# A change to a kernel

A Trainium2 kernel in Tile for eight cores. Each change is traced through the code before it is run; then its result is given, and at the end why.

## The inputs

From the reference program:

~~~python
kernel_name = 'mk_hybrid_d1_jaxref_r8_c76305'
~~~

The reference program's inputs, by name, type and shape, before any split over the cores:

~~~text
L0_attn_a_x: bfloat16 [4, 1024, 128]
L0_attn_a_Wq: bfloat16 [128, 128]
L0_attn_a_bq: bfloat16 [128]
L0_attn_a_Wk: bfloat16 [128, 128]
L0_attn_a_bk: bfloat16 [128]
L0_attn_a_Wv: bfloat16 [128, 128]
L0_attn_a_bv: bfloat16 [128]
L0_attn_a_Wo: bfloat16 [128, 128]
L0_attn_a_bo: bfloat16 [128]
L0_attn_a_layerscale: bfloat16 [128]
L0_attn_b_Wq: bfloat16 [128, 1024]
L0_attn_b_Wk: bfloat16 [128, 1024]
L0_attn_b_Wv: bfloat16 [128, 1024]
L0_attn_b_Wo: bfloat16 [1024, 128]
L0_ffn_ln_g: bfloat16 [128]
L0_ffn_ln_b: bfloat16 [128]
L0_ffn_router_w: bfloat16 [128, 8]
L0_ffn_eg: bfloat16 [8, 128]
L0_ffn_eb: bfloat16 [8, 128]
L0_ffn_W1: bfloat16 [8, 128, 512]
L0_ffn_b1: bfloat16 [8, 512]
L0_ffn_W2: bfloat16 [8, 128, 512]
L0_ffn_b2: bfloat16 [8, 512]
L0_ffn_Wo: bfloat16 [8, 512, 128]
L0_ffn_bo: bfloat16 [8, 128]
~~~

## The kernel

This version passes the check below.

~~~python
import math
import concourse.bass as bass
import concourse.tile as tile
import concourse.dve_ops as dops
from concourse import mybir
F32 = mybir.dt.float32
BF = mybir.dt.bfloat16
FP16 = mybir.dt.float16
ALU = mybir.AluOpType
ACT = mybir.ActivationFunctionType
AX = mybir.AxisListType
PSUM = bass.MemoryType.PSUM
EPS = 1e-5
def input_shard_spec():
    return {"L0_attn_a_x": (("core_a", "core_b"), None, None)}
class K:
    pass
def rsqrt(nc, c, out, var, n):
    nc.vector.tensor_scalar(out, var, EPS, None, ALU.add)
    nc.gpsimd.tensor_tensor(out, out, c.nhalf[:, 0:n], ALU.pow)
def stats(nc, pool, src, n, tag):
    st = pool.tile([128, n, 6], F32, name=f"st_{tag}", tag=f"st_{tag}")
    mv = pool.tile([128, n, 2], F32, name=f"mv_{tag}", tag=f"mv_{tag}")
    for i in range(n):
        nc.vector.bn_stats(st[:, i, :], src(i))
    for i in range(n):
        nc.vector.bn_aggr(mv[:, i, :], st[:, i, :])
    return mv
def ln_stats(nc, c, pool, src, n, tag):
    mv = stats(nc, pool, src, n, tag)
    rs = pool.tile([128, n], F32, name=f"rs_{tag}", tag=f"rs_{tag}")
    rsqrt(nc, c, rs[:], mv[:, :, 1], n)
    return mv, rs
def eye(nc, t, n=128):
    nc.gpsimd.memset(t, 0.0)
    nc.gpsimd.affine_select(out=t, in_=t, compare_op=ALU.not_equal, fill=1.0,
                            base=0, pattern=[[-1, n]], channel_multiplier=1)
def consts(nc, c, pool):
    c.idh = pool.tile([128, 128], FP16, name="idh")
    eye(nc, c.idh[:])
    c.cen = pool.tile([128, 128], FP16, name="cen")
    nc.vector.tensor_scalar(c.cen[:], c.idh[:], 1.0 / 128, None, ALU.subtract)
    c.nhalf = pool.tile([128, 16], F32, name="nhalf")
    nc.vector.memset(c.nhalf[:], -0.5)
    c.one = pool.tile([128, 16], F32, name="one")
    nc.vector.memset(c.one[:], 1.0)
    c.onesb = pool.tile([128, 128], BF, name="onesb")
    nc.vector.memset(c.onesb[:], 1.0)
def consts2(nc, c, pool):
    c.idb = pool.tile([128, 128], BF, name="idb")
    nc.gpsimd.tensor_copy(c.idb[:], c.idh[:])
    c.id32 = pool.tile([128, 128], F32, name="id32")
    nc.gpsimd.tensor_copy(c.id32[:], c.idh[:])
    c.ind = pool.tile([128, 16], BF, name="ind")
    nc.gpsimd.memset(c.ind[:], 1.0)
    nc.gpsimd.affine_select(out=c.ind[:], in_=c.ind[:], compare_op=ALU.is_ge, fill=0.0,
                            base=7, pattern=[[8, 16]], channel_multiplier=-1)
    c.m0 = pool.tile([128, 8, 16], F32, name="m0")
    nc.gpsimd.memset(c.m0[:], 1.0)
    nc.gpsimd.memset(c.m0[:, :, 0:1], 0.0)
    c.rr, c.d1 = [], []
    for k in range(2):
        c.rr.append(pool.tile([128, 8, 16], F32, name=f"rr{k}"))
        c.d1.append(pool.tile([128, 8, 16], F32, name=f"d1{k}"))
        nc.gpsimd.memset(c.rr[k][:], 0.0)
        nc.gpsimd.memset(c.d1[k][:], 0.0)
    c.sel = pool.tile([128, 8, 128], BF, name="sel")
    nc.gpsimd.tensor_copy(c.sel[:].rearrange("p g (j r) -> p (g j) r", r=8), c.idb[:, :, None].to_broadcast([128, 128, 8]))
def attn_a(tc, nc, c, ins, par, g):
    P = "L0_attn_a_"
    x = ins[P + "x"]
    with tc.tile_pool(name="aa", bufs=1) as p, tc.tile_pool(name="aaps", bufs=1, space=PSUM) as pp:
        xb = p.tile([128, 8, 128], BF, name="xb")
        W4 = p.tile([128, 4, 128], BF, name="W4")
        nc.sync.dma_start(out=xb[:, 0:4, :], in_=x[0, bass.ds(par * 512, 512), :].rearrange("(p i) d -> p i d", i=4))
        for j, n in enumerate(("Wq", "Wk", "Wv", "Wo")):
            nc.scalar.dma_start(out=W4[:, j, :], in_=ins[P + n][:, :])
        nc.sync.dma_start(out=xb[:, 4:8, :], in_=x[0, bass.ds((1 - par) * 512, 512), :].rearrange("(p i) d -> p i d", i=4))
        bcol = p.tile([128, 5], BF, name="bcol")
        for j, n in enumerate(("bq", "bk", "bv", "bo", "layerscale")):
            nc.sync.dma_start(out=bcol[:, j:j + 1], in_=ins[P + n][:, None])
        c.load_rest()
        sg = p.tile([128, 1], F32, name="sg")
        nc.scalar.activation(sg[:], c.one[:, 0:1], ACT.Sqrt)
        epst = p.tile([128, 1], F32, name="epst")
        nc.vector.memset(epst[:], EPS)
        nlog = p.tile([128, 1], F32, name="nlog")
        nc.vector.memset(nlog[:], -math.log(1024.0))
        ws = p.tile([128, 3], F32, name="ws")
        nc.vector.tensor_reduce(ws[:], W4[:, 0:3, :], AX.X, ALU.add)
        cv = p.tile([128, 3], F32, name="cv")
        nc.vector.tensor_sub(cv[:], bcol[:, 0:3], ws[:])
        nc.vector.tensor_scalar(cv[:], cv[:], 1.0 / 128, None, ALU.mult)
        b32 = p.tile([128, 2], F32, name="b32")
        nc.vector.tensor_copy(b32[:], bcol[:, 3:5])
        Wc = p.tile([128, 4, 128], FP16, name="Wc")
        for j in range(3):
            nc.vector.tensor_scalar(Wc[:, j, :], W4[:, j, :], cv[:, j:j + 1], None, ALU.add)
        nc.gpsimd.tensor_scalar(Wc[:, 3, :], W4[:, 3, :], b32[:, 1:2], None, ALU.mult)
        wps = pp.tile([128, 4, 128], F32, name="wps", tag="t2")
        for j in range(4):
            nc.tensor.matmul(wps[:, j, :], Wc[:, j, :], c.cen[:] if j < 2 else c.idh[:], start=True, stop=True)
        WT = p.tile([128, 4, 128], FP16, name="WT")
        nc.scalar.copy(WT[:], wps[:])
        st = p.tile([128, 8, 6], F32, name="st")
        mv = p.tile([128, 8, 2], F32, name="mv")
        rs = p.tile([128, 8], F32, name="rs")
        xn = p.tile([128, 8, 128], FP16, name="xn")
        xnT = p.tile([128, 8, 128], FP16, name="xnT")
        for h in range(2):
            for i in range(4 * h, 4 * h + 4):
                nc.vector.bn_stats(st[:, i, :], xb[:, i, :])
            for i in range(4 * h, 4 * h + 4):
                nc.vector.bn_aggr(mv[:, i, :], st[:, i, :])
            r = rs[:, 4 * h:4 * h + 4]
            nc.scalar.activation(r, mv[:, 4 * h:4 * h + 4, 1], ACT.Sqrt, bias=epst[:])
            nc.vector.reciprocal(r, r)
            for i in range(4 * h, 4 * h + 4):
                nc.vector.tensor_scalar(xn[:, i, :], xb[:, i, :], mv[:, i, 0:1], rs[:, i:i + 1], ALU.subtract, ALU.mult)
            tp = pp.tile([128, 4, 128], FP16, name="tp", tag=("t", "w2")[h])
            for i in range(4):
                nc.tensor.transpose(tp[:, i, :], xn[:, 4 * h + i, :], c.idh[:])
            nc.scalar.activation(xnT[:, 4 * h:4 * h + 4, :], tp[:], ACT.Identity, bias=c.one[:, 0:1])
        nc.scalar.activation(sg[:], rs[:, 4:5], ACT.Sigmoid)
        consts2(nc, c, g)
        dbo = p.tile([128, 128], FP16, name="dbo")
        nc.gpsimd.tensor_scalar(dbo[:], c.idh[:], b32[:, 0:1], b32[:, 1:2], ALU.mult, ALU.mult)
        qk = p.tile([128, 3, 512], FP16, name="qk")
        sq = p.tile([128, 3, 512], BF, name="sq")
        qps = pp.tile([128, 4, 128], F32, name="qps", tag="w", bufs=2)
        for i in range(4):
            nc.tensor.matmul(qps[:, i, :], xnT[:, i, :], WT[:, 0, :], start=True, stop=True)
        qt = p.tile([128, 4, 128], FP16, name="qt")
        nc.scalar.copy(qt[:], qps[:])
        qmv, qv = ln_stats(nc, c, p, lambda i: qps[:, i, :], 4, "q")
        qdg = p.tile([128, 4, 128], FP16, name="qdg")
        for i in range(4):
            nc.vector.tensor_scalar(qdg[:, i, :], c.idh[:], qv[:, i:i + 1], None, ALU.mult)
        v = p.tile([128, 8, 128], BF, name="v")
        kv = pp.tile([128, 8], F32, name="kv", tag="w3")
        rks = [p.tile([128, 4], F32, name=f"rk{h}") for h in range(2)]
        for h in range(2):
            kps = pp.tile([128, 512], F32, name="kps", tag="w", bufs=2)
            nc.tensor.matmul(kps[:], WT[:, 1, :], xnT[:, 4 * h:4 * h + 4, :], start=True, stop=True)
            nc.scalar.activation(sq[:, 1 + h, :], kps[:], ACT.Square)
            nc.vector.tensor_copy(qk[:, 1 + h, :], kps[:])
            for i in range(4):
                nc.tensor.matmul(kv[:, 4 * h + i:4 * h + i + 1], sq[:, 1 + h, i * 128:(i + 1) * 128], c.onesb[:, 0:1], start=True, stop=True)
            r = rks[h][:]
            nc.vector.tensor_scalar(r, kv[:, 4 * h:4 * h + 4], 128.0 * EPS, None, ALU.add)
            nc.gpsimd.tensor_tensor(r, r, c.nhalf[:, 0:4], ALU.pow)
        qT = pp.tile([128, 4, 128], F32, name="qT", tag="w2")
        for i in range(4):
            nc.tensor.matmul(qT[:, i, :], qt[:, i, :], qdg[:, i, :], start=True, stop=True)
        nc.vector.tensor_copy(qk[:, 0, :].rearrange("p (a b) -> p a b", a=4), qT[:])
        for h in range(2):
            vp = pp.tile([128, 4, 128], F32, name="vp", tag="t2")
            for i in range(4):
                nc.tensor.matmul(vp[:, i, :], xnT[:, 4 * h + i, :], WT[:, 2, :], start=True, stop=True)
            nc.scalar.copy(v[:, 4 * h:4 * h + 4, :], vp[:])
        at = p.tile([128, 8, 512], BF, name="at")
        oT = pp.tile([128, 512], F32, name="oT", tag="w2")
        bps = pp.tile([128, 128], F32, name="bps", tag="w3")
        nc.tensor.matmul(bps[:], c.onesb[:], dbo[:], start=True, stop=True)
        nc.vector.tensor_tensor(c.x1[:], xb[:, 0:4, :], bps[:, None, :].to_broadcast([128, 4, 128]), ALU.add)
        for k in range(8):
            s = pp.tile([128, 512], F32, name="s", tag="w", bufs=2)
            nc.tensor.matmul(s[:], qk[:, 1 + k // 4, (k % 4) * 128:(k % 4) * 128 + 128], qk[:, 0, :], start=True, stop=True)
            nc.scalar.activation(at[:, k, :], s[:], ACT.Sigmoid, bias=nlog[:], scale=rks[k // 4][:, k % 4:k % 4 + 1])
            nc.tensor.matmul(oT[:], v[:, k, :], at[:, k, :], start=(k == 0), stop=(k == 7))
        oTs = p.tile([128, 4, 128], BF, name="oTs")
        nc.vector.tensor_copy(oTs[:].rearrange("p a b -> p (a b)"), oT[:])
        pr = pp.tile([128, 4, 128], F32, name="pr", tag="t2")
        for i in range(4):
            nc.tensor.matmul(pr[:, i, :], oTs[:, i, :], WT[:, 3, :], start=True, stop=True)
        nc.vector.tensor_add(c.x1[:], c.x1[:], pr[:])
def ffn_dma(nc, c, ins, p, praw):
    P = "L0_ffn_"
    c.W1 = praw.tile([128, 8, 512], BF, name="W1")
    c.W2 = praw.tile([128, 8, 512], BF, name="W2")
    c.Wo = p.tile([128, 8, 4, 128], BF, name="Wo")
    c.e16 = p.tile([16, 128], BF, name="e16")
    nc.sync.dma_start(out=c.e16[0:8, :], in_=ins[P + "eg"][:, :])
    nc.sync.dma_start(out=c.e16[8:16, :], in_=ins[P + "eb"][:, :])
    c.b12 = p.tile([128, 2, 512], BF, name="b12")
    nc.vector.memset(c.b12[:], 0.0)
    nc.sync.dma_start(out=c.b12[0:8, 0, :], in_=ins[P + "b1"][:, :])
    nc.sync.dma_start(out=c.b12[0:8, 1, :], in_=ins[P + "b2"][:, :])
    for h in range(4):
        for t, n in ((c.W2, "W2"), (c.W1, "W1")):
            nc.sync.dma_start(out=t[:, 2 * h:2 * h + 2, :], in_=ins[P + n][2 * h:2 * h + 2].rearrange("e d h -> d e h"))
        if h == 0:
            c.rwb = p.tile([128, 8], BF, name="rwb")
            nc.sync.dma_start(out=c.rwb[:], in_=ins[P + "router_w"][:, :])
            c.gb = p.tile([1, 256], BF, name="gb")
            nc.sync.dma_start(out=c.gb[:, 0:128], in_=ins[P + "ln_g"][None, :])
            nc.sync.dma_start(out=c.gb[:, 128:256], in_=ins[P + "ln_b"][None, :])
    c.bo = p.tile([128, 128], BF, name="bo")
    nc.vector.memset(c.bo[:], 0.0)
    nc.sync.dma_start(out=c.bo[0:8, :], in_=ins[P + "bo"][:, :])
    for h in range(4):
        nc.sync.dma_start(out=c.Wo[:, 2 * h:2 * h + 2], in_=ins[P + "Wo"][2 * h:2 * h + 2].rearrange("e (p c) d -> p e c d", c=4))
def ffn_prep(nc, c, p, pp):
    c.rw = p.tile([128, 8], F32, name="rw")
    nc.gpsimd.tensor_copy(c.rw[:], c.rwb[:])
    c.lngb = p.tile([128, 2, 128], F32, name="lngb")
    gp = pp.tile([128, 256], F32, name="g", tag="h", bufs=6)
    nc.tensor.matmul(gp[:], c.onesb[0:1, :], c.gb[:], start=True, stop=True)
    nc.scalar.copy(c.lngb[:].rearrange("p a b -> p (a b)"), gp[:])
    t = pp.tile([128, 16], BF, name="tpe", tag="h", bufs=6)
    nc.tensor.transpose(t[:], c.e16[:], c.idb[0:16, 0:16])
    c.eT = p.tile([128, 16], F32, name="eT")
    nc.scalar.copy(c.eT[:], t[:])
    c.dT = p.tile([128, 8], F32, name="dT")
    nc.gpsimd.tensor_sub(c.dT[:], c.eT[:, 8:16], c.eT[:, 0:8])
    nc.gpsimd.tensor_scalar(c.dT[:], c.dT[:], 1.0 / 128, None, ALU.mult)
    c.b12s = p.tile([128, 2, 512], BF, name="b12s")
    nc.vector.tensor_scalar(c.b12s[:], c.b12[:], 1.0 / 128, None, ALU.mult)
    c.Wf = p.tile([128, 8, 2, 512], FP16, name="Wf")
def fold_weights(nc, c, p, pp):
    A = p.tile([128, 8, 128], FP16, name="A")
    for e in range(8):
        nc.gpsimd.tensor_scalar(A[:, e, :], c.idh[:], c.eT[:, e:e + 1], c.dT[:, e:e + 1], ALU.mult, ALU.add)
    for e in range(8):
        for j, W in ((1, c.W2), (0, c.W1)):
            w = pp.tile([128, 512], F32, name="wf", tag="h", bufs=6)
            nc.tensor.matmul(w[:], A[:, e, :], W[:, e, :], start=True, stop=False)
            nc.tensor.matmul(w[:], c.idb[:, e:e + 1].to_broadcast([128, 128]), c.b12s[:, j, :], start=False, stop=True)
            nc.scalar.copy(c.Wf[:, e, j, :], w[:])
def ffn(tc, nc, c, xin, xout, n, g):
    with tc.tile_pool(name=f"ff{n}", bufs=1) as p, tc.tile_pool(name=f"ffp{n}", bufs=1, space=PSUM) as pp:
        if n == 0:
            ffn_prep(nc, c, g, pp)
        mv = stats(nc, p, lambda i: xin[:, i, :], 4, "f0")
        r2 = p.tile([128, 4], F32, name="r2")
        nc.vector.tensor_scalar(r2[:], mv[:, :, 1], 1.0 + EPS, EPS * EPS, ALU.mult, ALU.add)
        nc.gpsimd.tensor_tensor(r2[:], r2[:], c.nhalf[:, 0:4], ALU.pow)
        xf = p.tile([128, 4, 128], F32, name="xf")
        for i in range(4):
            nc.vector.tensor_scalar(xf[:, i, :], xin[:, i, :], mv[:, i, 0:1], r2[:, i:i + 1], ALU.subtract, ALU.mult)
        nc.vector.tensor_mul(xf[:], xf[:], c.lngb[:, 0:1, :].to_broadcast([128, 4, 128]))
        nc.vector.tensor_add(xf[:], xf[:], c.lngb[:, 1:2, :].to_broadcast([128, 4, 128]))
        mv3, rs3 = ln_stats(nc, c, p, lambda i: xf[:, i, :], 4, "f3")
        xh = p.tile([128, 4, 128], FP16, name="xh")
        for i in range(4):
            nc.vector.tensor_scalar(xh[:, i, :], xf[:, i, :], mv3[:, i, 0:1], rs3[:, i:i + 1], ALU.subtract, ALU.mult)
        tp2 = pp.tile([128, 4, 128], FP16, name="tp2", tag="acc")
        for i in range(4):
            nc.tensor.transpose(tp2[:, i, :], xh[:, i, :], c.idh[:])
        xT = p.tile([128, 512], FP16, name="xT")
        nc.scalar.activation(xT[:].rearrange("p (a b) -> p a b", a=4), tp2[:], ACT.Identity, bias=c.one[:, 0:1])
        tp = pp.tile([128, 4, 128], F32, name="tp", tag="y")
        for i in range(4):
            nc.tensor.transpose(tp[:, i, :], xf[:, i, :], c.id32[:])
        xfT = p.tile([128, 4, 128], F32, name="xfT")
        nc.scalar.copy(xfT[:], tp[:])
        lgp = pp.tile([128, 4, 8], F32, name="lgp", tag="y")
        for i in range(4):
            nc.tensor.matmul(lgp[:, i, :], xfT[:, i, :], c.rw[:], start=True, stop=True)
        lg = p.tile([128, 4, 8], F32, name="lg")
        nc.vector.tensor_copy(lg[:], lgp[:])
        top = p.tile([128, 4, 8], F32, name="top")
        for i in range(4):
            nc.vector.max(top[:, i, :], lg[:, i, :])
        th = p.tile([128, 4], F32, name="th")
        g2 = p.tile([128, 4], F32, name="g2")
        nc.vector.tensor_sub(g2[:], top[:, :, 0], top[:, :, 1])
        nc.scalar.activation(th[:], g2[:], ACT.Tanh, scale=0.5)
        nc.vector.tensor_scalar(g2[:], th[:], -0.5, 0.5, ALU.mult, ALU.add)
        gate = p.tile([128, 4, 8], F32, name="gate")
        m1 = p.tile([128, 4, 8], F32, name="m1")
        bc = lambda t: t.to_broadcast([128, 4, 8])
        nc.vector.tensor_tensor(gate[:], lg[:], bc(top[:, :, 1:2]), ALU.is_ge)
        nc.vector.tensor_tensor(m1[:], lg[:], bc(top[:, :, 0:1]), ALU.is_ge)
        nc.vector.tensor_tensor(gate[:], gate[:], bc(g2[:, :, None]), ALU.mult)
        nc.vector.tensor_tensor(m1[:], m1[:], bc(th[:, :, None]), ALU.mult)
        nc.vector.tensor_add(gate[:], gate[:], m1[:])
        dg = p.tile([128, 8, 4, 128], FP16, name="dg")
        for e in range(8):
            nc.gpsimd.tensor_tensor(dg[:, e], c.idh[:, None, :].to_broadcast([128, 4, 128]),
                                    gate[:, :, e:e + 1].to_broadcast([128, 4, 128]), ALU.mult)
        if n == 0:
            fold_weights(nc, c, p, pp)
        acc = pp.tile([128, 4, 128], F32, name="acc", tag="acc")
        def second(e, hd):
            y = pp.tile([128, 4, 128], F32, name="y", tag="y")
            nc.tensor.matmul(y[:], c.idb[:, e:e + 1].to_broadcast([128, 128]), c.bo[:, None, :].to_broadcast([128, 4, 128]), start=True, stop=False, skip_group_check=True)
            for i in range(4):
                for k in range(4):
                    nc.tensor.matmul(y[:, i, :], hd[:, k, i * 128:(i + 1) * 128], c.Wo[:, e, k, :], start=False, stop=(k == 3), skip_group_check=True)
            yc = p.tile([128, 4, 128], FP16, name="yc", tag="yc", bufs=2)
            nc.vector.tensor_scalar(yc[:], y[:], 10000.0, -10000.0, ALU.min, ALU.max)
            return yc
        def gated(e, yc):
            for i in range(4):
                nc.tensor.matmul(acc[:, i, :], dg[:, e, i, :], yc[:, i, :], start=(e == 0 and i == 0), stop=(e == 7), skip_group_check=True)
        def layer1(st, j):
            e, kk = st // 2, st % 2
            ts = []
            for k in range(2):
                t = pp.tile([128, 512], F32, name=f"h{j}", tag="h", bufs=6)
                nc.tensor.matmul(t[:], c.Wf[:, e, j, :].rearrange("p (q k) -> p k q", k=4)[:, 2 * kk + k, :], xT[:], start=True, stop=True)
                ts.append(t)
            return ts
        def clipped(h2):
            cr = p.tile([128, 2, 512], FP16, name="cr", tag="cr", bufs=2)
            for k in range(2):
                nc.scalar.copy(cr[:, k, :], h2[k][:])
            cl = p.tile([128, 2, 512], FP16, name="cl", tag="cl", bufs=3)
            nc.vector.tensor_scalar(cl[:], cr[:], 20.0, -20.0, ALU.min, ALU.max)
            return cl
        cl = clipped(layer1(0, 1))
        hd, phd, yc = None, None, None
        for st in range(16):
            e, kk = st // 2, st % 2
            if kk == 0:
                phd, hd = hd, p.tile([128, 4, 512], FP16, name="hd", tag="hd", bufs=3)
            sl = p.tile([128, 2, 512], FP16, name="sl", tag="sl", bufs=3)
            nc.scalar.activation(sl[:], cl[:], ACT.Silu)
            if st < 15:
                cl = clipped(layer1(st + 1, 1))
            h1 = layer1(st, 0)
            for k in range(2):
                nc.vector.custom_op(dops.TENSOR_MUL_SAT, out=hd[:, 2 * kk + k, :], in0=h1[k][:], in1=sl[:, k, :], s0=10000.0, s1=-10000.0)
            if phd is not None:
                if kk == 0:
                    yc = second(e - 1, phd)
                else:
                    gated(e - 1, yc)
        prev = hd
        gated(7, second(7, prev))
        nc.vector.tensor_add(xout[:], xin[:], acc[:])
def weights_of(nc, c, pw, Mv, rL, rr, d1, tmp):
    nc.vector.tensor_tensor(rr[:, :, 0:15], Mv[:, :, 0:15], rL[:, :, 0:15], ALU.mult)
    nc.vector.tensor_copy(d1[:, :, 15], rL[:, :, 15])
    nc.vector.tensor_tensor_scan(tmp[:, ::-1], rr[:].rearrange("p a b -> p (a b)")[:, ::-1],
                                 d1[:].rearrange("p a b -> p (a b)")[:, ::-1], 0.0, ALU.mult, ALU.add)
def flash(tc, nc, c, p, KT, QT, V, oT, stat):
    ET = mybir.EngineType
    ND = {7: (6, 6)}
    with tc.tile_pool(name="abw", bufs=1) as pw, tc.tile_pool(name="abp1", bufs=1, space=PSUM) as pp, \
            tc.manual_schedule(engines={ET.PE, ET.Activation, ET.DVE, ET.Pool}):
        st = {}
        def S(i, t):
            if i >= 8:
                return
            if t == 0:
                st[i] = K()
                st[i].E = pw.tile([128, 2, 8, 512], BF, name="E", tag="E", bufs=3)
            s = pp.tile([128, 2, 512], F32, name="s", tag="s", bufs=2)
            for h in range(2):
                nc.tensor.matmul(s[:, h, :], KT[64 * h:64 * h + 64, i, t * 128:(t + 1) * 128],
                                 QT[64 * h:64 * h + 64, i, :], start=True, stop=True)
            st[i].s = getattr(st[i], "s", {})
            st[i].s[t] = s
        def ex(i, t):
            nc.scalar.activation(st[i].E[:, :, t, :], st[i].s[t][:], ACT.Exp, scale=0.125)
        def Lsum(i, t):
            k = st[i]
            if t == 0:
                k.L = pp.tile([128, 8, 16], F32, name="L", tag="L")
            for h in range(2):
                for q in range(4):
                    nc.tensor.matmul(k.L[:, 4 * h + q, :], k.E[:, h, t, q * 128:(q + 1) * 128], c.ind[:],
                                     start=(t == 0 and h == 0 and q == 0), stop=(t == 7), skip_group_check=True)
        def mx(i, t):
            k = st[i]
            if t == 1:
                k.m = pw.tile([128, 2, 512], BF, name="m", tag="m", bufs=2)
                nc.vector.tensor_tensor(k.m[:], k.E[:, :, 0, :], k.E[:, :, 1, :], ALU.max)
            elif t > 1:
                nc.vector.tensor_tensor(k.m[:], k.m[:], k.E[:, :, t, :], ALU.max)
        def lnL(k):
            k.lL = pw.tile([128, 8, 16], F32, name="lL", tag="lL", bufs=2)
            nc.scalar.activation(k.lL[:], k.L[:], ACT.Ln)
        def recL(k):
            k.rL = pw.tile([128, 8, 16], F32, name="rL", tag="rL", bufs=2)
            nc.scalar.activation(k.rL[:], k.lL[:], ACT.Exp, scale=-1.0)
        def tpm(k):
            k.tp = pp.tile([128, 8, 128], BF, name="tpm", tag="x")
            for g in range(8):
                nc.tensor.transpose(k.tp[:, g, :], k.m[:, g // 4, (g % 4) * 128:(g % 4) * 128 + 128], c.idb[:])
        def runmax(i, k):
            bm = pw.tile([128, 128], F32, name="bm", tag="bm", bufs=2)
            nc.vector.tensor_reduce(bm[:], k.tp[:].rearrange("q g (j r) -> q (g j) r", r=8), AX.X, ALU.max)
            k.M = pw.tile([128, 8, 16], F32, name="M", tag="M", bufs=2)
            nc.vector.tensor_tensor_scan(k.M[:].rearrange("p a b -> p (a b)"), c.m0[:].rearrange("p a b -> p (a b)"), bm[:], 0.0, ALU.mult, ALU.max)
            nc.gpsimd.tensor_copy(stat[:, i, :, 0], k.M[:, :, 0])
            nc.gpsimd.tensor_copy(stat[:, i, :, 1], k.M[:, :, 15])
        def wts(i, k):
            k.w = pw.tile([128, 128], BF, name="w", tag="w", bufs=2)
            weights_of(nc, c, pw, k.M, k.rL, c.rr[i % 2], c.d1[i % 2], k.w)
        def wtr(k):
            k.wtp = pp.tile([128, 128], BF, name="wtp", tag="x")
            nc.tensor.transpose(k.wtp[:], k.w[:], c.idb[:])
        def wTc(k):
            k.wT = pw.tile([128, 128], BF, name="wT", tag="wT", bufs=2)
            nc.scalar.copy(k.wT[:], k.wtp[:])
        def expand(k, h):
            wp = pp.tile([128, 4, 128], F32, name="wp", tag="x")
            for q in range(4):
                nc.tensor.matmul(wp[:, q, :], c.sel[:, 4 * h + q, :], k.wT[:], start=True, stop=True)
            k.wp = wp
        def wcopy(k, h):
            k.wsb = getattr(k, "wsb", {})
            k.wsb[h] = pw.tile([128, 512], BF, name="wsb", tag="wsb", bufs=4)
            nc.scalar.copy(k.wsb[h][:], k.wp[:].rearrange("p a b -> p (a b)"))
        def mulD(i, k, h):
            n = ND.get(i, (5, 4))[h]
            if h == 0:
                k.PD = pw.tile([128, 2, 6, 512], FP16, name="PD", tag="PD", bufs=2)
            nc.vector.tensor_tensor(k.PD[:, h, 0:n], k.E[:, h, 0:n], k.wsb[h][:, None, :].to_broadcast([128, n, 512]), ALU.mult)
        def mulP(i, k, h, t):
            n = ND.get(i, (5, 4))[h]
            k.PP = getattr(k, "PP", {})
            if t < n:
                return
            k.PP[h, t] = pw.tile([128, 512], FP16, name="PP", tag="PP", bufs=10)
            nc.gpsimd.tensor_tensor(k.PP[h, t][:], k.E[:, h, t], k.wsb[h][:], ALU.mult)
        def PV(i, t):
            k = st[i]
            if t == 0:
                k.o = pp.tile([128, 512], F32, name="ops", tag="o", bufs=2)
            for h in range(2):
                r = k.PP[h, t][:] if (h, t) in k.PP else k.PD[:, h, t]
                nc.tensor.matmul(k.o[64 * h:64 * h + 64, :], V[:, t, (2 * i + h) * 64:(2 * i + h + 1) * 64], r, start=(t == 0), stop=(t == 7))
        S(0, 0)
        for i in range(11):
            for t in range(8):
                if t < 7:
                    S(i, t + 1)
                else:
                    S(i + 1, 0)
                if i < 8:
                    ex(i, t)
                a, b, d = st.get(i - 1), st.get(i - 2), st.get(i - 3)
                if a is not None and t == 0:
                    Lsum(i - 1, 7)
                    mx(i - 1, 7)
                if i < 8:
                    if t == 2:
                        Lsum(i, 0)
                    if t >= 2:
                        Lsum(i, t - 1)
                    if t >= 1:
                        mx(i, t - 1)
                if a is not None:
                    if t == 0:
                        tpm(a)
                        lnL(a)
                    if t == 1:
                        recL(a)
                        runmax(i - 1, a)
                    if t == 2:
                        wts(i - 1, a)
                    if t == 4:
                        wtr(a)
                        wTc(a)
                    if t == 5:
                        expand(a, 0)
                        wcopy(a, 0)
                    if t == 6:
                        mulD(i - 1, a, 0)
                        mulP(i - 1, a, 0, 5)
                        expand(a, 1)
                        wcopy(a, 1)
                    if t == 7:
                        mulD(i - 1, a, 1)
                        mulP(i - 1, a, 1, 4)
                        mulP(i - 1, a, 1, 5)
                        mulP(i - 1, a, 0, 6)
                        mulP(i - 1, a, 1, 6)
                        mulP(i - 1, a, 0, 7)
                        mulP(i - 1, a, 1, 7)
                if b is not None and t >= 1:
                    PV(i - 2, t - 1)
                if d is not None and t == 0:
                    PV(i - 3, 7)
                    nc.scalar.copy(oT[:, i - 3, :], d.o[:])
def flash_shifted(tc, nc, c, p, KT, QT, V, oT):
    with tc.tile_pool(name="abw2", bufs=1) as pw, tc.tile_pool(name="abp3", bufs=1, space=PSUM) as pp:
        for i in range(8):
            def scores(t, last):
                s = pp.tile([128, 2, 512], F32, name="s2", tag="s")
                for h in range(2):
                    nc.tensor.matmul(s[:, h, :], KT[64 * h:64 * h + 64, i, t * 128:(t + 1) * 128],
                                     QT[64 * h:64 * h + 64, i, :], start=True, stop=last, skip_group_check=True)
                return s
            mx = pw.tile([128, 2, 512], F32, name="mx2", tag="mx")
            for t in range(8):
                s = scores(t, True)
                if t == 0:
                    nc.vector.tensor_copy(mx[:], s[:])
                else:
                    nc.vector.tensor_tensor(mx[:], mx[:], s[:], ALU.max)
            mq = pw.tile([128, 8], F32, name="mq", tag="mq")
            for g in range(8):
                tp = pp.tile([128, 128], F32, name="tpf", tag="x")
                nc.tensor.transpose(tp[:], mx[:, g // 4, (g % 4) * 128:(g % 4) * 128 + 128], c.id32[:])
                nc.vector.tensor_reduce(mq[:, g:g + 1], tp[:], AX.X, ALU.max)
            mb = pw.tile([128, 8], BF, name="mb", tag="mb")
            nc.vector.tensor_scalar(mb[:], mq[:], -1.0, None, ALU.mult)
            mt = pp.tile([8, 128], BF, name="mt", tag="x")
            nc.tensor.transpose(mt[:], mb[:], c.idb[:])
            mT = pw.tile([8, 128], BF, name="mT", tag="mT")
            nc.vector.tensor_copy(mT[:], mt[:])
            E = pw.tile([128, 2, 8, 512], BF, name="E2", tag="E")
            for t in range(8):
                s = scores(t, False)
                for g in range(8):
                    nc.tensor.matmul(s[:, g // 4, (g % 4) * 128:(g % 4) * 128 + 128], c.idb[0:8, g:g + 1].to_broadcast([8, 128]), mT[:],
                                     start=False, stop=True, skip_group_check=True)
                nc.scalar.activation(E[:, :, t, :], s[:], ACT.Exp, scale=0.125)
            L = pp.tile([128, 8, 16], F32, name="L2", tag="L")
            for h in range(2):
                for q in range(4):
                    for t in range(8):
                        nc.tensor.matmul(L[:, 4 * h + q, :], E[:, h, t, q * 128:(q + 1) * 128], c.ind[:], start=(t == 0), stop=(t == 7))
            m = pw.tile([128, 2, 512], BF, name="m2", tag="m")
            nc.vector.tensor_tensor(m[:], E[:, :, 0, :], E[:, :, 1, :], ALU.max)
            for t in range(2, 8):
                nc.vector.tensor_tensor(m[:], m[:], E[:, :, t, :], ALU.max)
            tp = pp.tile([128, 8, 128], BF, name="tpm2", tag="x")
            for g in range(8):
                nc.tensor.transpose(tp[:, g, :], m[:, g // 4, (g % 4) * 128:(g % 4) * 128 + 128], c.idb[:])
            bm = pw.tile([128, 128], F32, name="bm2", tag="bm")
            nc.vector.tensor_reduce(bm[:], tp[:].rearrange("q g (j r) -> q (g j) r", r=8), AX.X, ALU.max)
            M = pw.tile([128, 8, 16], F32, name="M2", tag="M")
            nc.vector.tensor_tensor_scan(M[:].rearrange("p a b -> p (a b)"), c.m0[:].rearrange("p a b -> p (a b)"), bm[:], 0.0, ALU.mult, ALU.max)
            rL = pw.tile([128, 8, 16], F32, name="rL2", tag="rL")
            nc.vector.tensor_scalar(rL[:], L[:], 1e-30, None, ALU.max)
            nc.vector.reciprocal(rL[:], rL[:])
            w = pw.tile([128, 128], BF, name="w2", tag="w")
            weights_of(nc, c, pw, M, rL, c.rr[0], c.d1[0], w)
            wtp = pp.tile([128, 128], BF, name="wtp2", tag="x")
            nc.tensor.transpose(wtp[:], w[:], c.idb[:])
            wT = pw.tile([128, 128], BF, name="wT2", tag="wT")
            nc.vector.tensor_copy(wT[:], wtp[:])
            o = pp.tile([128, 512], F32, name="o2", tag="o")
            Pm = pw.tile([128, 2, 8, 512], FP16, name="Pm2", tag="Pm")
            for h in range(2):
                wp = pp.tile([128, 4, 128], F32, name="wp2", tag="x")
                for q in range(4):
                    nc.tensor.matmul(wp[:, q, :], c.sel[:, 4 * h + q, :], wT[:], start=True, stop=True)
                wsb = pw.tile([128, 512], BF, name="wsb2", tag="wsb")
                nc.vector.tensor_copy(wsb[:], wp[:].rearrange("p a b -> p (a b)"))
                nc.vector.tensor_tensor(Pm[:, h], E[:, h], wsb[:, None, :].to_broadcast([128, 8, 512]), ALU.mult)
                for t in range(8):
                    nc.tensor.matmul(o[64 * h:64 * h + 64, :], V[:, t, (2 * i + h) * 64:(2 * i + h + 1) * 64], Pm[:, h, t, :], start=(t == 0), stop=(t == 7))
            nc.vector.tensor_copy(oT[:, i, :], o[:])
def attn_b(tc, nc, c, ins, xin, xout):
    P = "L0_attn_b_"
    with tc.tile_pool(name="ab", bufs=1) as p:
        Wq = c.Wqkv[:, 0]
        Wk = c.Wqkv[:, 1]
        Wv = c.Wqkv[:, 2]
        KT = p.tile([128, 8, 1024], FP16, name="KT")
        QT = p.tile([128, 8, 512], FP16, name="QT")
        V = p.tile([128, 8, 1024], FP16, name="V")
        with tc.tile_pool(name="ab0", bufs=1) as p0, tc.tile_pool(name="abp0", bufs=1, space=PSUM) as pp:
            gath = p0.tile([128, 8, 512], FP16, name="gath")
            xT = p0.tile([128, 512], FP16, name="xTb")
            xo = p0.tile([128, 2, 512], FP16, name="xo")
            mv, rs = ln_stats(nc, c, p, lambda i: xin[:, i, :], 4, "b0")
            xh = p0.tile([128, 4, 128], FP16, name="xhb")
            for i in range(4):
                nc.vector.tensor_scalar(xh[:, i, :], xin[:, i, :], mv[:, i, 0:1], rs[:, i:i + 1], ALU.subtract, ALU.mult)
            tp = pp.tile([128, 4, 128], FP16, name="tpx", tag="t")
            for i in range(4):
                nc.tensor.transpose(tp[:, i, :], xh[:, i, :], c.idh[:])
            qx = p0.tile([128, 512], FP16, name="qx")
            nc.scalar.copy(qx[:].rearrange("p (a b) -> p a b", a=4), tp[:])
            for i in range(4):
                nc.vector.tensor_copy(xT[:].rearrange("d (i m j r) -> d i j m r", i=4, m=2, j=8)[:, i],
                                      tp[:, i, :].rearrange("d (j m r) -> d j m r", j=8, m=2))
            with tc.collective(replica_groups=[list(range(8))], shared_outs=[gath[:]], sems=1) as cc:
                (recv,) = cc.sems
                inc = cc.remote_dma_broadcast_einops(gath[:], xT[:], remote_sem=recv, repeat="R p f -> S p R f")
                cc.wait_inc(recv, inc, acquire=[gath[:]])
            nc.sync.dma_start(out=xo[:], in_=gath[:, bass.ds(c.bat * 2, 2), :])
            xp = p0.tile([128, 8, 128], FP16, name="xp")
            for hb in range(2):
                nc.vector.tensor_copy(xp[:, :, hb * 64:(hb + 1) * 64], xo[:, hb, :].rearrange("d (t s) -> d t s", t=8))
            ev = [0]
            def evac(out, in_):
                ev[0] += 1
                (nc.scalar.copy if ev[0] % 2 else nc.vector.tensor_copy)(out, in_)
            for h2 in range(4):
                ps = pp.tile([128, 2, 512], F32, name="qp", tag="qp", bufs=3)
                for k in range(2):
                    hp = 2 * h2 + k
                    nc.tensor.matmul(ps[:, k, :], Wq[:, hp * 128:(hp + 1) * 128], qx[:], start=True, stop=True)
                evac(QT[:, 2 * h2:2 * h2 + 2, :], ps[:])
            for hp in range(8):
                ps = pp.tile([128, 2, 512], F32, name="kp", tag="qp", bufs=3)
                for hb in range(2):
                    nc.tensor.matmul(ps[:, hb, :], Wk[:, hp * 128:(hp + 1) * 128], xp[:, 4 * hb:4 * hb + 4, :], start=True, stop=True)
                evac(KT[:, hp, :].rearrange("p (a b) -> p a b", a=2), ps[:])
            for t in range(8):
                ps = pp.tile([128, 2, 512], F32, name="vp", tag="qp", bufs=3)
                for hb in range(2):
                    nc.tensor.matmul(ps[:, hb, :], xp[:, t, :], Wv[:, hb * 512:(hb + 1) * 512], start=True, stop=True)
                evac(V[:, t, :].rearrange("p (a b) -> p a b", a=2), ps[:])
        oT = p.tile([128, 8, 512], FP16, name="oT")
        stat = p.tile([128, 8, 8, 2], F32, name="stat")
        flag = p.tile([1, 1], mybir.dt.int32, name="flag")
        flash(tc, nc, c, p, KT, QT, V, oT, stat)
        with tc.tile_pool(name="abf", bufs=1, space=PSUM) as pp:
            ok = p.tile([128, 2], F32, name="ok")
            nc.vector.tensor_reduce(ok[:, 0:1], stat[:, :, :, 0].rearrange("p a b -> p (a b)"), AX.X, ALU.min)
            nc.vector.tensor_reduce(ok[:, 1:2], stat[:, :, :, 1].rearrange("p a b -> p (a b)"), AX.X, ALU.max)
            okb = p.tile([128, 2], BF, name="okb")
            nc.vector.tensor_scalar(okb[:, 0:1], ok[:, 0:1], 1e-20, None, ALU.is_ge)
            nc.vector.tensor_scalar(okb[:, 1:2], ok[:, 1:2], 1e20, None, ALU.is_le)
            fp = pp.tile([1, 2], F32, name="fp")
            nc.tensor.matmul(fp[:], c.onesb[:, 0:1], okb[:], start=True, stop=True)
            fs = p.tile([1, 1], F32, name="fs")
            nc.vector.tensor_reduce(fs[:], fp[:], AX.X, ALU.min)
            nc.vector.tensor_scalar(flag[:], fs[:], 127.5, None, ALU.is_lt)
        fv = nc.values_load(flag[0:1, 0:1], min_val=0, max_val=1)
        with tc.If(fv > 0):
            flash_shifted(tc, nc, c, p, KT, QT, V, oT)
        with tc.tile_pool(name="abp2", bufs=1, space=PSUM) as pp:
            y = pp.tile([128, 4, 128], F32, name="yb")
            for i in range(4):
                for hp in range(8):
                    nc.tensor.matmul(y[:, i, :], oT[:, hp, i * 128:(i + 1) * 128], c.Wob[:, hp, :], start=(hp == 0), stop=(hp == 7))
            nc.vector.tensor_add(xout[:], xin[:], y[:])
def kernel(tc, ins, outs):
    nc = tc.nc
    c = K()
    out = outs[0]
    pid = nc.partition_id()
    par = pid % 2
    c.bat = pid // 2
    with tc.tile_pool(name="glob", bufs=1) as g:
        consts(nc, c, g)
        c.x1 = g.tile([128, 4, 128], F32, name="x1")
        c.x2 = g.tile([128, 4, 128], F32, name="x2")
        c.Wqkv = g.tile([128, 3, 1024], BF, name="Wqkv")
        c.Wob = g.tile([128, 8, 128], BF, name="Wob")
        with tc.tile_pool(name="raw", bufs=1) as praw:
            def load_rest():
                ffn_dma(nc, c, ins, g, praw)
                for j, n in enumerate(("Wq", "Wk", "Wv")):
                    nc.sync.dma_start(out=c.Wqkv[:, j, :], in_=ins["L0_attn_b_" + n][:, :])
                nc.sync.dma_start(out=c.Wob[:], in_=ins["L0_attn_b_Wo"][:, :].rearrange("(a p) d -> p a d", p=128))
            c.load_rest = load_rest
            attn_a(tc, nc, c, ins, par, g)
            ffn(tc, nc, c, c.x1, c.x2, 0, g)
        attn_b(tc, nc, c, ins, c.x2, c.x1)
        ffn(tc, nc, c, c.x1, c.x2, 1, g)
        with tc.tile_pool(name="fin", bufs=1) as p:
            mine = p.tile([128, 512], BF, name="mine")
            nc.vector.tensor_copy(mine[:], c.x2[:].rearrange("p a b -> p (a b)"))
            every = p.tile([128, 8, 512], BF, name="every")
            with tc.collective(replica_groups=[list(range(8))], shared_outs=[every[:]], sems=1) as cc:
                (recv,) = cc.sems
                inc = cc.remote_dma_broadcast_einops(every[:], mine[:], remote_sem=recv, repeat="R p f -> S p R f")
                cc.wait_inc(recv, inc, acquire=[every[:]])
            ov = out[:, :, :].rearrange("b s d -> (b s) d").rearrange("(r p i) d -> p r (i d)", r=8, p=128)
            nc.sync.dma_start(out=ov, in_=every[:])
~~~

## The check

Each version is built for the chip and then run in the instruction-level simulator with its race detector on. The run must end, and the outputs must be finite and agree with the reference within bounds. A version can fail by a data race, a semaphore race, a deadlock, NaN or inf, wrong values, a read of memory that it has not written, or a refusal by the build. The simulator fills memory that was never written with NaN and refuses most reads of bytes that still belong to an earlier tile. Tile gives a tile its slot at its first write; tiles of one tag take their slots in the order in which the code first writes them, while other ready work may be reordered; a deadlock over slots is found when the kernel is built.

## Change 1, to the kernel above

~~~diff
--- before.py
+++ after.py
@@ -337,7 +337,7 @@
                                  d1[:].rearrange("p a b -> p (a b)")[:, ::-1], 0.0, ALU.mult, ALU.add)
 def flash(tc, nc, c, p, KT, QT, V, oT, stat):
     ET = mybir.EngineType
-    ND = {7: (6, 6)}
+    ND = {6: (6, 6), 7: (7, 6)}
     with tc.tile_pool(name="abw", bufs=1) as pw, tc.tile_pool(name="abp1", bufs=1, space=PSUM) as pp, \
             tc.manual_schedule(engines={ET.PE, ET.Activation, ET.DVE, ET.Pool}):
         st = {}
@@ -370,14 +370,11 @@
                 nc.vector.tensor_tensor(k.m[:], k.E[:, :, 0, :], k.E[:, :, 1, :], ALU.max)
             elif t > 1:
                 nc.vector.tensor_tensor(k.m[:], k.m[:], k.E[:, :, t, :], ALU.max)
-        def lnL(k):
-            k.lL = pw.tile([128, 8, 16], F32, name="lL", tag="lL", bufs=2)
-            nc.scalar.activation(k.lL[:], k.L[:], ACT.Ln)
         def recL(k):
             k.rL = pw.tile([128, 8, 16], F32, name="rL", tag="rL", bufs=2)
-            nc.scalar.activation(k.rL[:], k.lL[:], ACT.Exp, scale=-1.0)
+            nc.vector.reciprocal(k.rL[:], k.L[:])
         def tpm(k):
-            k.tp = pp.tile([128, 8, 128], BF, name="tpm", tag="x")
+            k.tp = pp.tile([128, 8, 128], BF, name="tpm", tag="x", bufs=2)
             for g in range(8):
                 nc.tensor.transpose(k.tp[:, g, :], k.m[:, g // 4, (g % 4) * 128:(g % 4) * 128 + 128], c.idb[:])
         def runmax(i, k):
@@ -391,27 +388,28 @@
             k.w = pw.tile([128, 128], BF, name="w", tag="w", bufs=2)
             weights_of(nc, c, pw, k.M, k.rL, c.rr[i % 2], c.d1[i % 2], k.w)
         def wtr(k):
-            k.wtp = pp.tile([128, 128], BF, name="wtp", tag="x")
+            k.wtp = pp.tile([128, 128], BF, name="wtp", tag="x", bufs=2)
             nc.tensor.transpose(k.wtp[:], k.w[:], c.idb[:])
         def wTc(k):
             k.wT = pw.tile([128, 128], BF, name="wT", tag="wT", bufs=2)
             nc.scalar.copy(k.wT[:], k.wtp[:])
         def expand(k, h):
-            wp = pp.tile([128, 4, 128], F32, name="wp", tag="x")
+            wp = pp.tile([128, 4, 128], F32, name="wp", tag="x", bufs=2)
             for q in range(4):
                 nc.tensor.matmul(wp[:, q, :], c.sel[:, 4 * h + q, :], k.wT[:], start=True, stop=True)
-            k.wp = wp
+            k.wp = getattr(k, "wp", {})
+            k.wp[h] = wp
         def wcopy(k, h):
             k.wsb = getattr(k, "wsb", {})
             k.wsb[h] = pw.tile([128, 512], BF, name="wsb", tag="wsb", bufs=4)
-            nc.scalar.copy(k.wsb[h][:], k.wp[:].rearrange("p a b -> p (a b)"))
+            nc.scalar.copy(k.wsb[h][:], k.wp[h][:].rearrange("p a b -> p (a b)"))
         def mulD(i, k, h):
-            n = ND.get(i, (5, 4))[h]
+            n = ND.get(i, (4, 4))[h]
             if h == 0:
-                k.PD = pw.tile([128, 2, 6, 512], FP16, name="PD", tag="PD", bufs=2)
+                k.PD = pw.tile([128, 2, 7, 512], FP16, name="PD", tag="PD", bufs=2)
             nc.vector.tensor_tensor(k.PD[:, h, 0:n], k.E[:, h, 0:n], k.wsb[h][:, None, :].to_broadcast([128, n, 512]), ALU.mult)
         def mulP(i, k, h, t):
-            n = ND.get(i, (5, 4))[h]
+            n = ND.get(i, (4, 4))[h]
             k.PP = getattr(k, "PP", {})
             if t < n:
                 return
@@ -420,7 +418,7 @@
         def PV(i, t):
             k = st[i]
             if t == 0:
-                k.o = pp.tile([128, 512], F32, name="ops", tag="o", bufs=2)
+                k.o = pp.tile([128, 512], F32, name="ops", tag="o")
             for h in range(2):
                 r = k.PP[h, t][:] if (h, t) in k.PP else k.PD[:, h, t]
                 nc.tensor.matmul(k.o[64 * h:64 * h + 64, :], V[:, t, (2 * i + h) * 64:(2 * i + h + 1) * 64], r, start=(t == 0), stop=(t == 7))
@@ -434,49 +432,46 @@
                 if i < 8:
                     ex(i, t)
                 a, b, d = st.get(i - 1), st.get(i - 2), st.get(i - 3)
-                if a is not None and t == 0:
-                    Lsum(i - 1, 7)
-                    mx(i - 1, 7)
+                if a is not None:
+                    if t == 0:
+                        Lsum(i - 1, 7)
+                        if b is not None:
+                            mulD(i - 2, b, 1)
+                        mx(i - 1, 7)
+                        recL(a)
+                    if t == 1:
+                        tpm(a)
+                    if t == 2:
+                        runmax(i - 1, a)
+                    if t == 3:
+                        wts(i - 1, a)
+                    if t == 5:
+                        wtr(a)
+                        wTc(a)
+                    if t == 6:
+                        expand(a, 0)
+                        expand(a, 1)
+                        wcopy(a, 0)
+                        wcopy(a, 1)
+                    if t == 7:
+                        mulD(i - 1, a, 0)
+                        for tt in range(4, 8):
+                            mulP(i - 1, a, 0, tt)
+                            mulP(i - 1, a, 1, tt)
                 if i < 8:
                     if t == 2:
                         Lsum(i, 0)
                     if t >= 2:
                         Lsum(i, t - 1)
-                    if t >= 1:
+                    if t >= 2:
                         mx(i, t - 1)
-                if a is not None:
-                    if t == 0:
-                        tpm(a)
-                        lnL(a)
+                if b is not None:
+                    for tt in {3: (0, 1), 4: (2,), 5: (3,), 6: (4,), 7: (5,)}.get(t, ()):
+                        PV(i - 2, tt)
+                if d is not None and t in (0, 1):
+                    PV(i - 3, 6 + t)
                     if t == 1:
-                        recL(a)
-                        runmax(i - 1, a)
-                    if t == 2:
-                        wts(i - 1, a)
-                    if t == 4:
-                        wtr(a)
-                        wTc(a)
-                    if t == 5:
-                        expand(a, 0)
-                        wcopy(a, 0)
-                    if t == 6:
-                        mulD(i - 1, a, 0)
-                        mulP(i - 1, a, 0, 5)
-                        expand(a, 1)
-                        wcopy(a, 1)
-                    if t == 7:
-                        mulD(i - 1, a, 1)
-                        mulP(i - 1, a, 1, 4)
-                        mulP(i - 1, a, 1, 5)
-                        mulP(i - 1, a, 0, 6)
-                        mulP(i - 1, a, 1, 6)
-                        mulP(i - 1, a, 0, 7)
-                        mulP(i - 1, a, 1, 7)
-                if b is not None and t >= 1:
-                    PV(i - 2, t - 1)
-                if d is not None and t == 0:
-                    PV(i - 3, 7)
-                    nc.scalar.copy(oT[:, i - 3, :], d.o[:])
+                        nc.scalar.copy(oT[:, i - 3, :], d.o[:])
 def flash_shifted(tc, nc, c, p, KT, QT, V, oT):
     with tc.tile_pool(name="abw2", bufs=1) as pw, tc.tile_pool(name="abp3", bufs=1, space=PSUM) as pp:
         for i in range(8):
@@ -548,9 +543,9 @@
                 for t in range(8):
                     nc.tensor.matmul(o[64 * h:64 * h + 64, :], V[:, t, (2 * i + h) * 64:(2 * i + h + 1) * 64], Pm[:, h, t, :], start=(t == 0), stop=(t == 7))
             nc.vector.tensor_copy(oT[:, i, :], o[:])
-def attn_b(tc, nc, c, ins, xin, xout):
+def attn_b(tc, nc, c, ins, p, xin, xout):
     P = "L0_attn_b_"
-    with tc.tile_pool(name="ab", bufs=1) as p:
+    if True:
         Wq = c.Wqkv[:, 0]
         Wk = c.Wqkv[:, 1]
         Wv = c.Wqkv[:, 2]
@@ -617,15 +612,18 @@
             fs = p.tile([1, 1], F32, name="fs")
             nc.vector.tensor_reduce(fs[:], fp[:], AX.X, ALU.min)
             nc.vector.tensor_scalar(flag[:], fs[:], 127.5, None, ALU.is_lt)
-        fv = nc.values_load(flag[0:1, 0:1], min_val=0, max_val=1)
-        with tc.If(fv > 0):
-            flash_shifted(tc, nc, c, p, KT, QT, V, oT)
-        with tc.tile_pool(name="abp2", bufs=1, space=PSUM) as pp:
-            y = pp.tile([128, 4, 128], F32, name="yb")
-            for i in range(4):
-                for hp in range(8):
-                    nc.tensor.matmul(y[:, i, :], oT[:, hp, i * 128:(i + 1) * 128], c.Wob[:, hp, :], start=(hp == 0), stop=(hp == 7))
-            nc.vector.tensor_add(xout[:], xin[:], y[:])
+        out_proj(tc, nc, c, oT, xin, xout)
+    def redo():
+        flash_shifted(tc, nc, c, p, KT, QT, V, oT)
+        out_proj(tc, nc, c, oT, xin, xout)
+    return flag, redo
+def out_proj(tc, nc, c, oT, xin, xout):
+    with tc.tile_pool(name="abp2", bufs=1, space=PSUM) as pp:
+        y = pp.tile([128, 4, 128], F32, name="yb")
+        for i in range(4):
+            for hp in range(8):
+                nc.tensor.matmul(y[:, i, :], oT[:, hp, i * 128:(i + 1) * 128], c.Wob[:, hp, :], start=(hp == 0), stop=(hp == 7))
+        nc.vector.tensor_add(xout[:], xin[:], y[:])
 def kernel(tc, ins, outs):
     nc = tc.nc
     c = K()
@@ -648,11 +646,17 @@
             c.load_rest = load_rest
             attn_a(tc, nc, c, ins, par, g)
             ffn(tc, nc, c, c.x1, c.x2, 0, g)
-        attn_b(tc, nc, c, ins, c.x2, c.x1)
-        ffn(tc, nc, c, c.x1, c.x2, 1, g)
+        c.x3 = g.tile([128, 4, 128], F32, name="x3")
+        with tc.tile_pool(name="ab", bufs=1) as p:
+            flag, redo = attn_b(tc, nc, c, ins, p, c.x2, c.x1)
+            ffn(tc, nc, c, c.x1, c.x3, 1, g)
+            fv = nc.values_load(flag[0:1, 0:1], min_val=0, max_val=1)
+            with tc.If(fv > 0):
+                redo()
+                ffn(tc, nc, c, c.x1, c.x3, 2, g)
         with tc.tile_pool(name="fin", bufs=1) as p:
             mine = p.tile([128, 512], BF, name="mine")
-            nc.vector.tensor_copy(mine[:], c.x2[:].rearrange("p a b -> p (a b)"))
+            nc.vector.tensor_copy(mine[:], c.x3[:].rearrange("p a b -> p (a b)"))
             every = p.tile([128, 8, 512], BF, name="every")
             with tc.collective(replica_groups=[list(range(8))], shared_outs=[every[:]], sems=1) as cc:
                 (recv,) = cc.sems
~~~

### Trace

1. The diff, hunk by hunk.
- `ND` becomes `{6: (6, 6), 7: (7, 6)}`, and the default pair becomes (4, 4).
- `lnL` and tag lL go. `recL` becomes `nc.vector.reciprocal(k.rL[:], k.L[:])`, a PSUM read on VectorE.
- Tag x gets 2 slots, and `k.wp` becomes a dict over h.
- `PD` grows from 6 to 7 rows. Tag o drops to 1 slot.
- The loop body is reordered. `mulD` for h=1 moves to t=0 of the following trip, `mx` starts at t=2, and `PV` runs at t=3..7 and then t=0,1.
- `attn_b` takes `p` from `kernel`, and the tail becomes `out_proj` with a `redo`. The second `ffn` writes `c.x3`, and the `If` wraps `redo` and a third `ffn`.

2. Do the PSUM banks of `flash` fit? Tag s is [128,2,512] F32, 2 banks, times 2 slots: 4. L takes 1. Tag x takes 2, as `tpm` is 8*128*2 = 2048 B and `wp` is 2048 B. Tag o takes 1. The sum is 8 of 8, so it fits.

3. SBUF in `flash`, in bytes.
- glob: 896 of constants, x1 to x3 6144, Wqkv 6144, Wob 2048, Wo 8192, e16, b12, rwb, gb and bo 3088, consts2 5408, rw, lngb, eT and dT 1152, b12s 2048, Wf 16384. That is 51504.
- ab: KT 16384, QT 8192, V 16384, oT 8192, about 900 of small tiles: near 50000.
- abw: E 49152, m 4096, rL, bm and M 3072, w and wT 1024, wsb 4096, PD 2*14336 = 28672, PP 10240: 100352.
- The total is near 202000 against roughly 208 KiB usable (212992), which the Trainium skill's SBUF page gives. About 11 KB remain.

4. Is the reciprocal legal and ordered? VectorE reads F32 PSUM with one PSUM input, which is allowed. L of head pair i-1 is closed by `Lsum(i - 1, 7)` at t=0, before `recL(a)`. The next L is first written by `Lsum(i, 0)` at t=2, behind that read through the single slot. `wts` at t=3 finds `rL` written, and `runmax` at t=2 gives M. Nothing is lost with `lnL`, because no other line reads `lL`.

5. Tag x over one trip: `tpm` slot 0 (t=1), `wtp` slot 1 (t=5), `wp[0]` slot 0 and `wp[1]` slot 1 (t=6). Slot 0 is released by the `runmax` reduction at t=2, and slot 1 by `wTc` at t=5, both earlier in the code. The next `tpm` needs `wcopy(a, 0)`, also earlier. No cycle arises.

6. Tag o with one slot: `PV(i - 2, 0)` is at t=3 of trip i, while `oT` of i-3 is copied at t=1 of the same trip after `PV(i - 3, 7)`. The slot is free in time.

7. PP with 10 slots: a middle trip has n = (4, 4), hence 8 tiles in the order (0,4),(1,4),(0,5),(1,5) and so on. Tile m of pair i-1 (m from 2) takes the slot of tile m-2 of pair i-2, at most index 5, which is (1,6). Its reader `PV(i-2, 6)` stands at t=0 of trip i+1, later in the text. Can GpSimd and TensorE wait on each other? TensorE before that point runs S, Lsum, `tpm`, `wtr`, `expand` and earlier PVs. S waits on `ex`, whose E slot needs `mulP` and `mulD` of pairs at least two older than the blocked ones. None needs the blocked Pool multiply. The chain ends.

8. The mx chain: `mx(i, 1)` at t=2 allocates m and reads E rows 0 and 1, both activated by then. `mx(i-1, 7)` at t=0 closes it, and `tpm` reads it at t=1. That is complete.

9. Who writes PD, h by h? `mulD(i - 1, a, 0)` at t=7 allocates PD and writes only `k.PD[:, 0, 0:n]`. For h=1 the only call is now
```
if a is not None:
    if t == 0:
        Lsum(i - 1, 7)
        if b is not None:
            mulD(i - 2, b, 1)
```
Trip i=1: b is None, no call. Trip i=2: a=st[1], b=st[0], so pair 0 gets h=1. Trip i=5: pair 3. Trip i=8: a=st[7], b=st[6], so pair 6.

10. Trip i=9 should serve pair 7. `a` is `st.get(8)`. Does `st[8]` exist? `S` begins `if i >= 8: return`, before `st[i] = K()`, so `S(8, 0)` at the end of trip 7 and all later calls create nothing. `a` is None, the whole block is skipped, and `mulD(7, b, 1)` is never emitted. Trip i=10 has a and b None. No other line writes `PD[:, 1]`.

11. Does something read it? For pair 7, n for h=1 is 6, so `mulP` stores only (1,6) and (1,7) in `k.PP`; (0,7) serves h=0. At trip 9, b=st[7], and t=3 calls `PV(7, 0)`. For h=1, `(1, 0)` is not in `k.PP`, so `r = k.PD[:, 1, 0]` is used as a matmul's moving operand. The same holds for rows 1 to 5.

12. What do those bytes hold? PD has 2 slots; pair 7 takes the slot of pair 5, whose h=1 half was written at trip 7. The new tile wrote only h=0 rows 0 to 6, 7168 B of 14336 per partition. The read meets bytes still belonging to pair 5's tile. The simulator refuses that read, so finite wrong heads are not reached first.

13. The remaining places. wsb has 4 slots: trip i, t=6 takes those of pair i-3, whose last reader `mulD(i-3, b, 1)` stood at t=0 of trip i-1. E of pair i-3 is freed by that same call and the `mulP` calls of that pair, all earlier in the code than `ex(i, 0)`. `c.x3` is written by `ffn` number 1 before `mine` reads it, and `c.x2` stays intact for `redo`. `KT`, `QT`, `V` and `oT` live through the `If`, since pool ab now encloses it.

14. Weighing: slots, banks and space close. The one fault is certain on every schedule and input: the h=1 product of the last head pair is dropped because its guard rests on a pair 8 that does not exist, and `PV(7, 0..5)` reads those rows. The forecast is a refused read of another tile's bytes.

Verdict before the run: it reads memory that it has not written, or goes out of bounds (chance of passing: 3 in 100).

### Result

The version read memory that it had not written, or went out of bounds.

~~~text
concourse.bass_interp.WorkerFailure: Worker process crashed during simulation: 1 (exit code 1), 2 (exit code 1), 3 (exit code 1), 4 (exit code 1), 5 (exit code 1), 6 (exit code 1), 7 (exit code 1), 8 (exit code 1)
Worker 1 raised RuntimeError: Attempt to read data for sbuf tensor PD_2595 (id: 296) accessed memory that's potentially conflicting with
- PD_2331 (line 409, id: 267)
(The other workers' errors are in this exception's `raised`, and on stderr.)
~~~

## Trying a fix

Steps 9 to 12 found it: `mulD(7, b, 1)` is never emitted. PD_2595 is likely pair 7's tile and PD_2331, allocated at line 409, likely pair 5's in the same slot. The call must depend on `b` alone; removing the `S` guard would instead create a pair 8.

~~~diff
--- before.py
+++ after.py
@@ -433,9 +433,9 @@
                     ex(i, t)
                 a, b, d = st.get(i - 1), st.get(i - 2), st.get(i - 3)
+                if b is not None and t == 0:
+                    mulD(i - 2, b, 1)
                 if a is not None:
                     if t == 0:
                         Lsum(i - 1, 7)
-                        if b is not None:
-                            mulD(i - 2, b, 1)
                         mx(i - 1, 7)
                         recL(a)
~~~

At trip 9, `b` is `st[7]`, so rows 0 to 5 of the h=1 half are written before `PV(7, 0)` at t=3. Trips 2 to 8 keep their VectorE order, and trip 10 finds no `st[8]`. No tile or slot is added; E, wsb and PD of pair 7 are all live. The remaining risk is a fault in the later `ffn` or `If` that the crash hid. Chance of passing: 90 in 100.

The patched version passed the check.

The run confirms that the product for the last head pair was missing and that emitting it is enough for the check; the patched version was not run on a chip. It cures the fault. It gives up nothing of the change: trips 2 to 8 keep their VectorE order, and no slot or tile is added. The run does not show which pair each tile of the message belonged to. The printed code shows no other place to mend.

## Why change 1 failed

The rule that decides the case comes from the check: most reads of bytes still belonging to an earlier tile are refused, and allocating a tile for one half writes nothing in the other. The first kernel was protected because it called `mulD(i - 1, a, 1)` at t=7 of trip 8, where `a` is `st[7]`.

A chip would be harmed too (not run): by the code, the second head of pair 7 would multiply V with leftover bytes in rows 0 to 5.

The trace in hindsight. The forecast was right. Steps 9 to 12 decided it. Recounting gives the same figures: 14336 B per `PD` tile, 7168 B written, 100352 B in abw, 8 PSUM banks. Step 12 says too much in one place: with n=(4, 4), trip 7 wrote only rows 0 to 3 of pair 5's h=1 half.

The message confirms that the clash is between two `PD` tiles; that they belong to pairs 7 and 5 remains an inference. The patched version keeps the same slots, pools and sizes, so its pass settles under the check that the space of step 3 suffices and that the slots of step 7 do not deadlock. No second fault showed.

To carry over. When a software-pipelined call moves to a later trip, run the drain trips by hand and check that its enclosing guard tests the stage the call serves, not a younger stage that no longer exists in those trips.
